# A change to a kernel

A Trainium2 kernel in raw Bass. Each change is traced through the code before it is run; then its result is given, and at the end why.

## The inputs

From the reference program:

~~~python
kernel_name = 'mk_vit_tower_d1_tok_img1024_r4_1ed54f'
~~~

The reference program's inputs, by name, type and shape:

~~~text
x: float32 [64, 3, 224, 224]
L0_tok_W: float32 [768, 256]
L0_attn_in_w: float32 [256, 256]
L0_attn_in_b: float32 [256]
L0_attn_mod_w1: float32 [256, 1024]
L0_attn_mod_b1: float32 [1024]
L0_attn_mod_w2: float32 [1024, 256]
L0_attn_mod_b2: float32 [256]
L0_attn_kernel: float32 [256, 64]
L0_attn_out_w: float32 [256, 256]
L0_attn_out_b: float32 [256]
L0_ffn_base_W: float32 [256, 256]
L0_ffn_base_b: float32 [256]
L0_ffn_shared_A: float32 [16, 256]
L0_ffn_shared_B: float32 [256, 16]
L0_ffn_routed_A: float32 [6, 16, 256]
L0_ffn_routed_B: float32 [6, 256, 16]
L0_ffn_router_W: float32 [6, 256]
L0_ffn_router_b: float32 [6]
~~~

## The kernel

This version passes the check below. Parts that the changes do not touch are left out, as marked.

~~~python
from collections import namedtuple
from contextlib import ExitStack
import numpy as np
import concourse.bass as bass
from concourse import mybir
F32 = mybir.dt.float32
F32R = mybir.dt.float32r
I32 = mybir.dt.int32
ACT = mybir.ActivationFunctionType
ALU = mybir.AluOpType
AX_X = mybir.AxisListType.X
P = 128
# ... lines 13 to 15 left out
FLAT = CHANNELS * PATCH * PATCH
DIM = 256
HID = 1024
TAPS = 64
EXPERTS, RANK = 6, 16
ROUTED = EXPERTS * RANK
# ... lines 22 to 28 left out
KT = FLAT // P
DH = DIM // P
HC = HID // P
HALF = N_TOK // 2
NF = HALF + 1
NFP = NF + 1
BANK = 512
TILE = 128
TILES = 3
N_TILES = IMAGES * N_TOK // TILE
ROUNDS = GROUPS + 1
H_SLOTS = 12
X1_RING = 2 * GT
Y_TILES = 5
Y_RING = Y_TILES * TILE
CHUNK = 2
# ... lines 45 to 73 left out
def tower_program(nc: bass.Bass, x_first, x_second, x_rest, tok_w, in_w, w1, w2, taps_t, out_w, base_wt,
# ... lines 75 to 77 left out
    with ctx:
        def sb(name, shape, dt=F32):
            return ctx.enter_context(nc.sbuf_tensor(name, shape, dt))
        def sem(name):
            return ctx.enter_context(nc.semaphore(name))
        def pair(name, shape):
            return sb(name + "_h", shape, F32R), sb(name + "_l", shape, F32R)
        tokw_h, tokw_l = pair("tokw", [P, KT, DIM])
        inw_h, inw_l = pair("inw", [P, DH, DIM])
        w1_h, w1_l = pair("w1", [P, DH, HID])
# ... lines 88 to 102 left out
        patches = sb("patches", [P, KT, TILES * TILE])
        patches_h, patches_l = pair("patches", [P, KT, TILES * TILE])
        h_sb = sb("h_sb", [P, H_SLOTS, DIM])
# ... lines 106 to 117 left out
        y_h, y_l = pair("y", [P, DH, Y_RING])
# ... lines 119 to 122 left out
        gate_small = sb("gate_small", [P, 8, TILES])
# ... lines 124 to 138 left out
        round_room = gate_room(TILES, gate_wide, gate_small, gate_cmp, rank_thr, router_bias, gated)
# ... lines 140 to 146 left out
        y_sin = prod[:, :, :].rearrange("p a n -> p (a n)")[:, 0:DH * PAIR * NF]\
            .rearrange("p (m i t) -> p m i t", m=DH, i=PAIR)
        rotating = ctx.enter_context(nc.psum_tensor("rotating", [P, 3, BANK], F32))
        turn = ctx.enter_context(nc.psum_tensor("turn", [P, 2, BANK], F32))
        rows_ps = ctx.enter_context(nc.psum_tensor("rows_ps", [P, 3, BANK], F32))
        rows_flat = rows_ps[:, :, :].rearrange("p b n -> p (b n)")
        round_routes = rows_ps[:, :, DIM:WIDE]
        last_base = (rotating[:, 0], rotating[:, 1], turn[:, 0])
        last_routes = turn[:, 1, 0:LAST_TILES * ROUTE_COLS].rearrange("p (t c) -> p t c", t=LAST_TILES)
        last_gated_h, last_gated_l = y_h[0:ROUTED + 1, 0, :], y_l[0:ROUTED + 1, 0, :]
        inverted = turn[:, :, :].rearrange("p m (i x t) -> p m i x t", i=PAIR, x=2)
        def bank(i, use):
            return rotating[:, (USES * i + use) % 3]
        tok_w_in = [sem(f"tok_w_in{n}") for n in range(KT // CHUNK)]
        first_in = [sem(f"first_in{n}") for n in range(KT // CHUNK)]
        second_in = sem("second_in")
        weight_in = {n: sem(n + "_in") for n in ("in_w", "w1", "w2", "dft", "route", "out_w", "routedb", "base")}
        ident_in = sem("ident_in")
        setup_in = sem("setup_in")
        out_bias_in = sem("out_bias_in")
        const_in = sem("const_in")
# ... lines 168 to 173 stand in the diff
        tok_w_hi = sem("tok_w_hi")
# ... lines 175 to 183 stand in the diff
        pe_embed = sem("pe_embed")
        pe_turn_x1 = sem("pe_turn_x1")
        pe_in = sem("pe_in")
        pe_w1 = sem("pe_w1")
# ... lines 188 to 196 left out
        act_patches_hi = sem("act_patches_hi")
        act_norm1 = sem("act_norm1")
# ... lines 199 to 202 left out
        act_gelu_hi = sem("act_gelu_hi")
        act_fold_hi = sem("act_fold_hi")
        act_y_sin = sem("act_y_sin")
        act_y_hi = sem("act_y_hi")
# ... lines 207 to 212 stand in the diff
        gelu_lo_late = sem("gelu_lo_late")
        dve_mod = sem("dve_mod")
        dve_fold_lo = sem("dve_fold_lo")
        dve_spec = sem("dve_spec")
# ... lines 217 to 228 left out
        out_v = out.rearrange("(n p) d -> p n d", p=TILE)
        blocks = lambda w: w.rearrange("(k p) n -> p k n", p=P)
# ... lines 231 to 238 left out
        tokw_wait = [place(flat_prod, 0, CHUNK, DIM), place(flat_prod, CHUNK * DIM, CHUNK, DIM),
                     place(flat_spec, 0, CHUNK, DIM)]
        second_wait = h_sb[:, H_SLOTS - KT:H_SLOTS, :]
        second_h = gelu_h[:, :, :].rearrange("p k t -> p (k t)")[:, 0:KT * DIM].rearrange("p (k t) -> p k t", k=KT)
        second_l = gelu_l[:, :, :].rearrange("p k t -> p (k t)")[:, 0:KT * DIM].rearrange("p (k t) -> p k t", k=KT)
        taps = flat_gelu[0:TAPS, HID:HID + DIM]
        tap_mats = flat_gelu[0:TAPS, HID + DIM:HID + DIM + 2 * NF].rearrange("p (c f) -> p c f", c=2)
        shared_a_sb = flat_fold[0:RANK, 2 * DIM:3 * DIM]
        shared_bt_sb = flat_proj[0:RANK, 2 * DIM:3 * DIM]
        dft_wait = flat_mod[0:NF, 2 * DIM:2 * DIM + 2 * NF].rearrange("p (c f) -> p c f", c=2)
        base_wait = place(flat_prod, 0, DH, DIM)
        w1_v, w2_v = blocks(w1), blocks(w2)
        half = HID // 2
        splits = {
            "in_w": [(blocks(in_w), place(flat_proj, 0, DH, DIM), inw_h[:, :, :], inw_l[:, :, :])],
            "w1": [(w1_v[:, 0, :], flat_gelu[:, 0:HID], w1_h[:, 0, :], w1_l[:, 0, :]),
                   (w1_v[:, 1, 0:half], flat_mod[:, 0:half], w1_h[:, 1, 0:half], w1_l[:, 1, 0:half]),
                   (w1_v[:, 1, half:HID], flat_fold[:, 0:half], w1_h[:, 1, half:HID], w1_l[:, 1, half:HID])],
# ... lines 257 to 259 left out
            "dft": [(None, dft_wait, dft_h[:, :, 0:NF], dft_l[:, :, 0:NF])],
            "route": [(blocks(route_w), place(flat_prod, 3 * DIM, DH, ROUTE_COLS), wide_h[:, :, DIM:WIDE],
                       wide_l[:, :, DIM:WIDE])],
            "out_w": [(blocks(out_w), place(flat_spec, 0, DH, DIM), outw_h[:, :, :], outw_l[:, :, :])],
            "routedb": [(routed_bt, flat_prod[0:ROUTED + 1, 2 * DIM:3 * DIM], routedb_h[:, :], routedb_l[:, :])],
            "base": [(blocks(base_wt), base_wait, wide_h[:, :, 0:DIM], wide_l[:, :, 0:DIM])],
        }
        ORDER = list(splits)
        SETUP_LOADS, CONST_LOADS = 5, 5
        block = ctx.enter_context(nc.Block())
        @block.sync
        def _(sp):
            def weight(n):
                for src, waiting, hi, lo in splits[n]:
# ... lines 274 to 281 stand in the diff
            def store(d):
                tiles = output_tiles(d)
                sp.wait_ge(dve_result, d + 1)
                slot = tiles[0] % H_SLOTS
                sp.dma_start(out_v[:, tiles[0]:tiles[-1] + 1, :], h_sb[:, slot:slot + len(tiles), :])\
# ... lines 287 to 292 stand in the diff
            sp.dma_start(out_bias[:, :], out_bias_d).then_inc(out_bias_in, 16)
            weight("in_w")
            sp.dma_start(taps, taps_t).then_inc(setup_in, 16)
            sp.dma_start(tap_mats[:, 0, :], cos_tap_d).then_inc(setup_in, 16)
            sp.dma_start(tap_mats[:, 1, :], sin_tap_d).then_inc(setup_in, 16)
            sp.dma_start(shared_a_sb, shared_a).then_inc(setup_in, 16)
            sp.dma_start(shared_bt_sb, shared_bt).then_inc(setup_in, 16)
# ... lines 300 to 302 left out
            sp.dma_start(biases[:, :], biases_d).then_inc(const_in, 16)
            sp.dma_start(inverse[:, 0, :], cos_inv_d).then_inc(const_in, 16)
            sp.dma_start(inverse[:, 1, :], sin_inv_d).then_inc(const_in, 16)
            sp.dma_start(rank_thr[:, :], rank_thr_d).then_inc(const_in, 16)
            sp.dma_start(router_bias[:, :], router_bias_d).then_inc(const_in, 16)
            sp.dma_start(dft_wait[:, 0, :], cos_fwd_d).then_inc(weight_in["dft"], 16)
            sp.dma_start(dft_wait[:, 1, :], sin_fwd_d).then_inc(weight_in["dft"], 16)
            sp.wait_ge(tok_w_lo, KT // CHUNK)
            for n in ("route", "out_w", "routedb", "base"):
                weight(n)
            for i in range(1, GROUPS):
                if i + 2 < ROUNDS:
                    load_patches(i + 2)
                else:
                    sp.wait_ge(pool_patches_lo, KT * (ROUNDS - 2))
                    sp.dma_start(last_thr, last_rank_thr_d).then_inc(last_consts, 16)
                    sp.dma_start(last_bias, last_router_bias_d).then_inc(last_consts, 16)
# ... lines 320 to 325 left out
            for n, tiles in enumerate(LAST_BANKS):
                sp.wait_ge(dve_result, last + n + 1)
                at, slot = first + tiles[0], (first + tiles[0]) % H_SLOTS
                sp.dma_start(out_v[:, at:at + len(tiles), :], h_sb[:, slot:slot + len(tiles), :])\
                    .then_inc(result_out, 16)
            sp.wait_ge(result_out, 16 * (last + len(LAST_BANKS)))
        @block.gpsimd
        def _(pool):
            def split_lo(n):
                pool.wait_ge(weight_hi, ORDER.index(n) + 1)
                for src, waiting, hi, lo in splits[n]:
                    ins = pool.tensor_tensor(lo, waiting, hi.bitcast(F32), ALU.subtract)
                ins.then_inc(weight_lo, 1)
            def patches_lo(r, ks):
                for k in ks:
# ... lines 341 to 355 stand in the diff
                                   gelu_h[:, 2 * j:2 * j + 2, :].bitcast(F32), ALU.subtract)\
                    .then_inc(gelu_lo_early, 1)
            def fold(g, m):
                pool.wait_ge(dve_mod, DH * g + m + 1)
# ... lines 360 to 364 left out
                fwd = modulated[:, m, :, 1:NF]
                back = modulated[:, m, :, N_TOK - 1:N_TOK - NF:-1]
                pool.tensor_tensor(folded[:, m, 0, :, 1:NF], fwd, back, ALU.add)
                pool.tensor_copy(folded[:, m, 0, :, 0:1], modulated[:, m, :, 0:1])
                pool.tensor_tensor(folded[:, m, 1, :, 1:NF], fwd, back, ALU.subtract).then_inc(pool_fold, 1)
# ... lines 370 to 382 stand in the diff
                if i == 1:
                    for n in ORDER[3:]:
                        split_lo(n)
# ... lines 386 to 394 left out
                if i + 2 < ROUNDS:
                    patches_lo(i + 2, range(2, KT))
# ... lines 397 to 403 left out
            pool.memset(y_h[ROUTED:ROUTED + 1, 0, :].bitcast(F32), 1.0).then_inc(last_ones_row, 1)
            pool.memset(y_l[ROUTED:ROUTED + 1, 0, :].bitcast(F32), 0.0).then_inc(last_ones_row, 1)
        @block.scalar
        def _(act):
            def split_hi(n):
                act.wait_ge(weight_in[n], 32 if n == "dft" else 16 * len(splits[n]))
                if n == "base":
                    act.wait_ge(base_sum, DH)
                for src, waiting, hi, lo in splits[n]:
                    ins = act.activation(hi, waiting, ACT.Copy)
                ins.then_inc(weight_hi, 1)
            def patches_hi(r):
                act.wait_ge(patches_in, 16 * (r - 1))
                act.wait_ge(pe_embed, 2 * r)
                for k in range(KT):
                    act.activation(patches_h[:, k, :], patches[:, k, :], ACT.Copy).then_inc(act_patches_hi, 1)
            def normalise(r, e):
# ... lines 421 to 432 stand in the diff
            def x1_hi(r):
                tiles = intake_tiles(r)
                act.wait_ge(pe_turn_x1, r + 1)
                for off, at, n in ring_spans(tiles[0] * TILE, len(tiles) * TILE, X1_RING):
                    ins = act.activation(x1_h[:, :, at:at + n], turn[:, :, off:off + n], ACT.Copy)
                ins.then_inc(act_x1_hi, 1)
            def project(g):
                for m in range(DH):
                    act.wait_ge(pe_in, DH * g + m + 1)
                    if m == 0:
                        if g > 0:
                            act.wait_ge(dve_mod, DH * g)
                        else:
                            act.wait_ge(const_in, 16 * CONST_LOADS)
                    act.activation(x_proj[:, m, :], bank(g + 1, IN[m])[:, 0:GT], ACT.Identity,
                                   bias=in_bias[:, m:m + 1]).then_inc(act_in, 1)
            def gelu_tile(g, k):
# ... lines 450 to 454 left out
                elif g > 0 and k in (4, 6):
                    act.wait_ge(gelu_lo_late, 2 * (g - 1) + k // 2 - 1)
                act.activation(gelu[:, k, :], bank(g + 1, UP[k])[:, 0:GT], ACT.Gelu,
                               bias=b1_bias[:, k:k + 1]).then_inc(act_gelu, 1)
            def gelu_hi(g, j):
                act.wait_ge(act_gelu, HC * g + 2 * j + 2)
                act.activation(gelu_h[:, 2 * j:2 * j + 2, :], gelu[:, 2 * j:2 * j + 2, :], ACT.Copy)\
                    .then_inc(act_gelu_hi, 1)
            def fold_hi(g):
                act.wait_ge(pe_turn_fold, g + 1)
                act.activation(fold_h[:, :, :], turn[0:NF, :, :], ACT.Copy).then_inc(act_fold_hi, 1)
            def y_sine(g):
                for m in range(DH):
                    act.wait_ge(pe_idft, DH * g + m + 1)
                    act.activation(y_sin[:, m], inverted[:, m, :, 1, 0:NF], ACT.Copy).then_inc(act_y_sin, 1)
            def y_hi(g):
                for m in range(DH):
                    act.wait_ge(dve_y, DH * g + m + 1)
                    for off, at, n in ring_spans(g * GT, GT, Y_RING):
                        ins = act.activation(y_h[:, m, at:at + n],
                                             y[:, m].rearrange("p i t -> p (i t)")[:, off:off + n], ACT.Copy)
                    ins.then_inc(act_y_hi, 1)
            def x2_hi(d, ps, hi):
                n = len(output_tiles(d)) * TILE
                for m in range(DH):
                    act.wait_ge(pe_turn_x2, DH * d + m + 1)
                    act.activation(hi[:, m, 0:n], ps[:, m, 0:n], ACT.Copy).then_inc(act_x2_hi, 1)
            def last_normalise():
                act.wait_ge(dve_ln, LN_STEPS * (GROUPS + 3))
                for t, j in enumerate(output_tiles(GROUPS)):
                    ins = act.activation(norm1[:, t, :], h_sb[:, j % H_SLOTS, :], ACT.Identity,
                                         bias=ln_tmp[:, 1, 0, t:t + 1], scale=ln_tmp[:, 0, 0, t:t + 1])
                ins.then_inc(act_last_norm, 1)
            def last_gated_hi():
                act.wait_ge(last_ones_row, 2)
                act.wait_ge(pe_turn_gated, GROUPS)
                act.activation(last_gated_h[0:ROUTED, 0:BANK], rotating[0:ROUTED, 2, :], ACT.Copy)\
                    .then_inc(act_gated_hi, 1)
                act.activation(last_gated_h[0:ROUTED, BANK:BANK + TILE], turn[0:ROUTED, 1, 0:TILE], ACT.Copy)\
                    .then_inc(act_gated_hi, 1)
            def gated_hi(d, ps):
# ... lines 496 to 504 stand in the diff
                act.activation(tokw_h[:, ks, :], tokw_wait[n], ACT.Copy).then_inc(tok_w_hi, 1)
                act.wait_ge(first_in[n], 16)
                for k in range(n * CHUNK, (n + 1) * CHUNK):
                    act.activation(patches_h[:, k, :], patches[:, k, :], ACT.Copy).then_inc(act_patches_hi, 1)
            act.wait_ge(second_in, 16)
            for k in range(KT):
                act.activation(second_h[:, k, :], second_wait[:, k, :], ACT.Copy).then_inc(act_patches_hi, 1)
# ... lines 512 to 525 stand in the diff
                mid, back, tail = i - 1, i - 2, i - 3
                project(mid)
                if in_range(back):
                    fold_hi(back)
# ... lines 530 to 543 left out
                if i == 1:
                    for n in ORDER[3:]:
# ... lines 546 to 551 left out
                normalise(i + 1, i + 1)
                x1_hi(i + 1)
                if in_range(back):
                    x2_hi(back, rows_ps, x2_h)
            last = GROUPS - 1
            project(last)
# ... lines 558 to 574 left out
            x2_hi(last - 1, rows_ps, x2_h)
# ... lines 576 to 579 left out
            x2_hi(last + 1, rotating, x1_h)
            gated_hi(last - 1, rotating[:, 2])
            last_gated_hi()
        @block.vector
        def _(dve):
            def first_rounds_lo():
                for n in range(KT // CHUNK):
                    ks = slice(n * CHUNK, (n + 1) * CHUNK)
# ... lines 588 to 606 stand in the diff
                for src, waiting, hi, lo in splits["w2"]:
                    ins = dve.tensor_tensor(lo, waiting, hi.bitcast(F32), ALU.subtract)
                ins.then_inc(w2_lo, 1)
            def bias_rows(n):
                return out_bias[:, :].rearrange("p (t d) -> p t d", t=1).broadcast_to([P, n, DIM])
            def keep_h(r):
                tiles = intake_tiles(r)
                if r >= 4:
# ... lines 615 to 625 stand in the diff
                    slot = tiles[1] % H_SLOTS
                    dve.tensor_tensor(h_sb[:, slot:slot + 2, :],
                                      rows_flat[:, DIM:3 * DIM].rearrange("p (t d) -> p t d", t=2),
                                      bias_rows(2), ALU.add).then_inc(dve_h, 1)
            def stats1(r):
# ... lines 631 to 640 stand in the diff
                    ins = dve.bn_stats(bn[:, 1 if r == 1 else 0, t, :], ps)
                return ins
            def stats2(d, which):
                dve.wait_ge(dve_h2, 2 * d + 2)
                for t, j in enumerate(output_tiles(d)):
                    ins = dve.bn_stats(bn[:, which, t, :], h_sb[:, j % H_SLOTS, :])
                return ins
            def layer_norm_scales(e, stats, norms, n, meanwhile=None):
# ... lines 649 to 657 left out
                link(dve.tensor_reduce(mean_m2, bn[:, norms, 0:n].rearrange("p w t (x f) -> p w t f x", x=2)
                                       [:, :, :, 1:3, :], AX_X, ALU.add), wait=False)
                diff, within, between = tmp(12), tmp(13), tmp(14)
                link(dve.tensor_tensor(diff, bn[:, norms, 0:n, 1], bn[:, norms, 0:n, 4], ALU.subtract))
                link(dve.tensor_scalar(within, mean_m2[:, :, :, 1], 1.0 / DIM, LN_EPS, ALU.mult, ALU.add),
# ... lines 663 to 666 left out
                link(dve.tensor_tensor(v, within, between, ALU.add))
                guess, r1, r = tmp(3), tmp(6), tmp(0)
                link(dve.tensor_scalar(guess.bitcast(I32), v.bitcast(I32), -0.5, RSQRT_MAGIC, ALU.mult, ALU.add))
# ... lines 670 to 686 left out
            def normalise(d, norm, which):
                for t, j in enumerate(output_tiles(d)):
                    ins = dve.tensor_scalar(norm[:, t, :], h_sb[:, j % H_SLOTS, :], ln_tmp[:, 0, which, t:t + 1],
                                            ln_tmp[:, 1, which, t:t + 1], ALU.mult, ALU.add)
                ins.then_inc(dve_norm2, 1)
# ... lines 692 to 700 left out
            def gate_range(e, routes, room):
# ... lines 702 to 719 left out
                link(dve.tensor_tensor(part, scaled, whole, ALU.subtract), wait=False)
                link(dve.tensor_scalar(power.bitcast(I32), whole, EXP_BIAS, EXP_UNIT, ALU.add, ALU.mult), wait=False)
# ... lines 722 to 739 left out
            def gate(e, routes, room):
# ... lines 741 to 756 left out
                link(dve.tensor_tensor(room.cmp[:, 0], other, own, ALU.subtract))
                flat = lambda c: room.cmp[:, c].rearrange("p t e f -> p (t e f)")
                link(dve.tensor_tensor(flat(1), flat(0), room.thr, ALU.is_gt))
                link(dve.tensor_reduce(room.wide[:, 3], room.cmp[:, 1], AX_X, ALU.add))
                link(dve.scalar_tensor_tensor(out=wide(4), in0=wide(3), scalar=1.5, in1=wide(2), op0=ALU.is_lt,
                                              op1=ALU.mult))
                link(dve.tensor_reduce(small(3), room.wide[:, 4], AX_X, ALU.add))
                link(dve.tensor_scalar(small(4), small(3), GATE_EPS, None, ALU.add))
# ... lines 765 to 773 left out
            def gelu_lo(g, j):
                dve.wait_ge(act_gelu_hi, 4 * g + j + 1)
                dve.tensor_tensor(gelu_l[:, 2 * j:2 * j + 2, :], gelu[:, 2 * j:2 * j + 2, :],
                                  gelu_h[:, 2 * j:2 * j + 2, :].bitcast(F32), ALU.subtract)\
                    .then_inc(gelu_lo_early if j < 2 else gelu_lo_late, 1)
            def modulate(g, m):
                dve.wait_ge(pe_w2, DH * g + m + 1)
                dve.wait_ge(act_in, DH * g + m + 1)
                if g > 0:
# ... lines 783 to 789 stand in the diff
            def fold_lo(g):
                dve.wait_ge(act_fold_hi, g + 1)
                dve.tensor_tensor(fold_l[:, :, :], turn[0:NF, :, :], fold_h[:, :, :].bitcast(F32),
                                  ALU.subtract).then_inc(dve_fold_lo, 1)
            def real_products(g):
# ... lines 795 to 797 left out
                dve.tensor_tensor(spec_y[0:NF, 0, :], turn[0:NF, 0, :], spec_k[:, 0, :], ALU.mult)
                dve.tensor_tensor(prod[0:NF, 0, :], turn[0:NF, 1, :], spec_k[:, 1, :], ALU.mult)
            def imaginary_products(g):
                dve.tensor_tensor(spec_y[0:NF, 1, :], turn[0:NF, 1, :], spec_k[:, 0, :], ALU.mult)
                dve.tensor_tensor(prod[0:NF, 1, :], turn[0:NF, 0, :], spec_k[:, 1, :], ALU.mult).then_inc(dve_spec, 1)
            def spectrum_of_y(g):
                dve.wait_ge(dve_spec, 3 * g + 1)
                dve.tensor_tensor(spec_y[0:NF, 0, :], spec_y[0:NF, 0, :], prod[0:NF, 0, :], ALU.subtract)\
                    .then_inc(dve_spec, 1)
                dve.tensor_tensor(spec_y[0:NF, 1, :], spec_y[0:NF, 1, :], prod[0:NF, 1, :], ALU.add)\
                    .then_inc(dve_spec, 1)
            def whole_y(g):
                for m in range(DH):
                    dve.wait_ge(act_y_sin, DH * g + m + 1)
                    dve.tensor_tensor(y[:, m, :, 0:NF], inverted[:, m, :, 0, 0:NF], y_sin[:, m], ALU.add)
                    dve.tensor_tensor(y[:, m, :, NF:N_TOK], inverted[:, m, :, 0, HALF - 1:0:-1],
                                      y_sin[:, m, :, HALF - 1:0:-1], ALU.subtract).then_inc(dve_y, 1)
            def y_lo(g):
                for m in range(DH):
                    dve.wait_ge(act_y_hi, DH * g + m + 1)
                    for off, at, n in ring_spans(g * GT, GT, Y_RING):
                        ins = dve.tensor_tensor(y_l[:, m, at:at + n],
                                                y[:, m].rearrange("p i t -> p (i t)")[:, off:off + n],
                                                y_h[:, m, at:at + n].bitcast(F32), ALU.subtract)
                    ins.then_inc(dve_y_lo, 1)
            def add_mixer(d, two, one):
# ... lines 824 to 827 left out
                dve.tensor_tensor(hs, two.rearrange("p (t d) -> p t d", t=2), hs, ALU.add).then_inc(dve_h2, 1)
                dve.wait_ge(pe_out, 2 * d + 2)
                hs = h_sb[:, slot + 2, :]
                dve.tensor_tensor(hs, one, hs, ALU.add).then_inc(dve_h2, 1)
            def x2_lo(d, ps, hi, lo):
                n = len(output_tiles(d)) * TILE
                for m in range(DH):
                    dve.wait_ge(act_x2_hi, DH * d + m + 1)
                    dve.tensor_tensor(lo[:, m, 0:n], ps[:, m, 0:n], hi[:, m, 0:n].bitcast(F32), ALU.subtract)\
                        .then_inc(dve_x2_lo, 1)
            def gated_lo(d, ps):
                n = len(output_tiles(d)) * TILE
                dve.wait_ge(act_gated_hi, d + 1)
                dve.tensor_tensor(gated_l[0:ROUTED, 0:n], ps[0:ROUTED, 0:n], gated_h[0:ROUTED, 0:n].bitcast(F32),
                                  ALU.subtract).then_inc(dve_gated_lo, 1)
            def last_gated_lo():
                dve.wait_ge(last_ones_row, 2)
                dve.wait_ge(act_gated_hi, GROUPS)
                dve.tensor_tensor(last_gated_l[0:ROUTED, 0:BANK], rotating[0:ROUTED, 2, :],
                                  last_gated_h[0:ROUTED, 0:BANK].bitcast(F32), ALU.subtract).then_inc(dve_gated_lo, 1)
                dve.wait_ge(act_gated_hi, GROUPS + 1)
                dve.tensor_tensor(last_gated_l[0:ROUTED, BANK:BANK + TILE], turn[0:ROUTED, 1, 0:TILE],
                                  last_gated_h[0:ROUTED, BANK:BANK + TILE].bitcast(F32), ALU.subtract)\
                    .then_inc(dve_gated_lo, 1)
            def last_finish():
                first = output_tiles(GROUPS - 1)[0]
                for n, tiles in enumerate(LAST_BANKS):
                    dve.wait_ge(pe_ffn, GROUPS + n)
                    slot = (first + tiles[0]) % H_SLOTS
                    hs = h_sb[:, slot:slot + len(tiles), :]
                    rows = last_base[n][:, 0:len(tiles) * DIM].rearrange("p (t d) -> p t d", d=DIM)
                    dve.tensor_tensor(hs, rows, hs, ALU.add).then_inc(dve_result, 1)
            def finish(d, rows):
                tiles = output_tiles(d)
                slot, n = tiles[0] % H_SLOTS, len(tiles)
                dve.wait_ge(pe_ffn, d + 1)
                hs = h_sb[:, slot, :]
# ... lines 865 to 879 stand in the diff
                mid, back, tail = i - 1, i - 2, i - 3
                if in_range(back):
                    fold_lo(back)
                if in_range(tail):
# ... lines 884 to 892 left out
                if in_range(tail):
                    finish(tail, rows_ps)
# ... lines 895 to 902 left out
                keep_h(i + 1)
                if in_range(back):
                    add_mixer(back, rows_ps[:, 2], bank(i, OUT)[:, 0:DIM])
                    stats = stats2(back, 1)
                layer_norm_scales(i + 1, stats, slice(0, 2 if in_range(back) else 1), 3)
                if in_range(back):
                    normalise(back, norm2, 1)
# ... lines 910 to 942 left out
            add_mixer(last, rotating[:, 1], rotating[:, 2, 0:DIM])
# ... lines 944 to 946 left out
            hs = h_sb[:, slot:slot + 2, :]
            dve.tensor_tensor(hs, rotating[:, 0].rearrange("p (t d) -> p t d", t=2), hs, ALU.add).then_inc(dve_h2, 2)
            stats = stats2(last + 1, 0)
            layer_norm_scales(GROUPS + 2, stats, slice(0, 2), 3)
            normalise(last, norm2, 1)
            gate_exp(last - 1, round_room)
            x2_lo(last, turn, x2_h, x2_l)
            x2_lo(last + 1, rotating, x1_h, x1_l)
# ... lines 955 to 958 left out
            gated_lo(last - 1, rotating[:, 2])
            gate(last, last_routes, last_room)
            finish(last - 1, rows_ps)
# ... lines 962 to 964 left out
        def _(pe):
            def mm3(ps, w_h, w_l, x_h, x_l, first, last, onto_read=False):
                pe.matmul(ps, w_h, x_h, start=first, stop=False, skip_group_check=onto_read)
                pe.matmul(ps, w_h, x_l, start=False, stop=False, skip_group_check=onto_read)
                return pe.matmul(ps, w_l, x_h, start=False, stop=last, skip_group_check=onto_read)
            def embed_block(ps, high, low, t, k):
# ... lines 971 to 993 stand in the diff
                for k in range(KT):
                    ins = embed_block(rows_flat[:, t * DIM:(t + 1) * DIM], patches_h, patches_l, t, k)
                if t > 0:
                    ins.then_inc(pe_embed, 1)
            def turn_x1(r):
                pe.wait_ge(act_norm1, r + 1)
                for m in range(DH):
                    for t in range(len(intake_tiles(r))):
                        ins = pe.transpose(turn[:, m, t * TILE:(t + 1) * TILE], norm1[:, t, m * P:(m + 1) * P],
                                           ident[:, :])
                ins.then_inc(pe_turn_x1, 1)
            def turn_x2(d, ps, norm):
                if d < GROUPS:
                    pe.wait_ge(dve_norm2, d + 1)
                for m in range(DH):
                    for t in range(len(output_tiles(d))):
                        ins = pe.transpose(ps[:, m, t * TILE:(t + 1) * TILE], norm[:, t, m * P:(m + 1) * P],
                                           ident[:, :])
                    ins.then_inc(pe_turn_x2, 1)
# ... lines 1013 to 1023 stand in the diff
                pe.wait_ge(dve_x1_lo, g + 2)
                for m in range(DH):
                    if m == 1 and g > 0:
                        pe.wait_ge(dve_mod, DH * g - 1)
                    for c in range(DH):
                        ins = mm3(bank(g + 1, IN[m])[:, 0:GT], inw_h[:, c, m * P:(m + 1) * P],
                                  inw_l[:, c, m * P:(m + 1) * P], x1_h[:, c, x1], x1_l[:, c, x1],
                                  c == 0, c == DH - 1)
                    ins.then_inc(pe_in, 1)
            def mlp_up(g, k):
                x1 = slice((g % 2) * GT, (g % 2) * GT + GT)
                for c in range(DH):
                    ins = mm3(bank(g + 1, UP[k])[:, 0:GT], w1_h[:, c, k * P:(k + 1) * P],
                              w1_l[:, c, k * P:(k + 1) * P], x1_h[:, c, x1], x1_l[:, c, x1], c == 0, c == DH - 1)
                ins.then_inc(pe_w1, 1)
            def mlp_down(g, m, cs):
                if g == 0 and m == 0:
                    pe.wait_ge(w2_lo, 1)
                for c in cs:
                    if m == 0 and c in (0, 2):
                        pe.wait_ge(gelu_lo_early, 2 * g + c // 2 + 1)
                    elif m == 0 and c in (4, 6):
                        pe.wait_ge(gelu_lo_late, 2 * g + c // 2 - 1)
                    ins = mm3(bank(g + 1, DOWN[m])[:, 0:GT], w2_h[:, c, m * P:(m + 1) * P],
# ... lines 1048 to 1051 left out
            def base_route(d, rows, hi, lo):
                pe.wait_ge(dve_x2_lo, DH * d + DH)
                for t in range(len(output_tiles(d))):
                    toks = slice(t * TILE, (t + 1) * TILE)
# ... lines 1056 to 1064 left out
            def routed(d, rows):
# ... lines 1066 to 1068 left out
                for t in range(len(output_tiles(d))):
                    toks = slice(t * TILE, (t + 1) * TILE)
# ... lines 1071 to 1073 left out
            def last_routes_products():
                pe.wait_ge(dve_x2_lo, DH * GROUPS + DH)
                for t in range(LAST_TILES):
                    hi, lo = (x2_h, x2_l) if t < 3 else (x1_h, x1_l)
                    toks = slice(t % 3 * TILE, (t % 3 + 1) * TILE)
                    for c in range(DH):
                        ins = mm3(last_routes[:, t, :], hi[:, c, toks], lo[:, c, toks], wide_h[:, c, DIM:WIDE],
# ... lines 1081 to 1085 left out
            def last_base_products():
                for t in range(LAST_TILES):
                    hi, lo = (x2_h, x2_l) if t < 3 else (x1_h, x1_l)
                    toks = slice(t % 3 * TILE, (t % 3 + 1) * TILE)
                    second = LAST_PLACES[t][1] == 1
                    for c in range(DH):
                        mm3(last_place(t), hi[:, c, toks], lo[:, c, toks], wide_h[:, c, 0:DIM], wide_l[:, c, 0:DIM],
                            c == 0 and not second, c == DH - 1, onto_read=second)
            def last_turn_gated():
                pe.wait_ge(gate_done, GROUPS)
                pe.wait_ge(dve_gated_lo, GROUPS - 1)
                for t in range(LAST_TILES):
                    ps = rotating[0:ROUTED, 2, t * TILE:(t + 1) * TILE] if t < 4 else turn[0:ROUTED, 1, 0:TILE]
                    ins = pe.transpose(ps, last_room.gated[:, t, :], ident[:, :])
                ins.then_inc(pe_turn_gated, 1)
            def last_routed():
                pe.wait_ge(dve_gated_lo, GROUPS)
                for n, tiles in enumerate(LAST_BANKS):
                    if 4 in tiles:
                        pe.wait_ge(dve_gated_lo, GROUPS + 1)
                    for t in tiles:
                        toks = slice(t * TILE, (t + 1) * TILE)
# ... lines 1108 to 1116 stand in the diff
                    for img in range(PAIR):
                        for m in range(DH):
                            c = img * DIM + m * P
                            ins = pe.transpose(turn[0:NFP, x, c:c + P], folded[:, m, x, img, :], ident[:, :])
                ins.then_inc(pe_turn_fold, 1)
            def dft(g):
                pe.wait_ge(dve_fold_lo, g + 1)
                for x in range(2):
                    ins = mm3(turn[0:NF, x, :], dft_h[:, x, 0:NF], dft_l[:, x, 0:NF], fold_h[:, x, :],
                              fold_l[:, x, :], True, True)
                ins.then_inc(pe_dft, 1)
            def inverse_dft(g):
                pe.wait_ge(dve_spec, 3 * g + 3)
                for m in range(DH):
                    for img in range(PAIR):
                        c = img * DIM + m * P
                        for x in range(2):
                            ins = pe.matmul(inverted[:, m, img, x, 0:NFP], spec_y[0:NF, x, c:c + P],
                                            inverse[:, x, :], start=True, stop=True)
                    ins.then_inc(pe_idft, 1)
            def mixer_out(tile, ps):
                toks = slice((tile % Y_TILES) * TILE, (tile % Y_TILES) * TILE + TILE)
                for c in range(DH):
                    ins = mm3(ps, y_h[:, c, toks], y_l[:, c, toks], outw_h[:, c, :], outw_l[:, c, :],
                              c == 0, c == DH - 1)
                return ins
            def mixer_tiles(d, two, one):
                tiles = output_tiles(d)
                mixer_out(tiles[0], two[:, 0:DIM])
# ... lines 1146 to 1167 stand in the diff
                if in_range(mid - 1):
                    pe.wait_ge(dve_mod, DH * mid)
                mlp_up(mid, 0)
                if in_range(back):
# ... lines 1172 to 1187 left out
                if in_range(tail):
                    routed(tail, rows_ps)
                mlp_up(mid, 7)
                if in_range(tail):
# ... lines 1192 to 1197 stand in the diff
                embed(i + 1, 1)
                if in_range(tail):
                    pe.wait_ge(dve_result, tail + 1)
                embed(i + 1, 2)
                pe.wait_ge(act_gelu, HC * mid + 6)
                if in_range(back):
                    pe.wait_ge(dve_y_lo, DH * back + DH)
                    mixer_tiles(back, rows_ps[:, 2], bank(i, OUT)[:, 0:DIM])
# ... lines 1206 to 1214 left out
                if in_range(back):
                    turn_x2(back, rows_ps, norm2)
            last = GROUPS - 1
            project(last)
            turn_fold(last - 1)
            base_route(last - 2, rows_ps, x2_h, x2_l)
# ... lines 1221 to 1289 left out
    earlier = np.tril(np.ones((EXPERTS, EXPERTS)), -1) * -TINY
# ... lines 1291 to 1344 left out
~~~

## The check

Each version is built for the chip and then run in the instruction-level simulator with its race detector on. The run must end, and the outputs must be finite and agree with the reference within bounds. A version can fail by a data race, a semaphore race, a deadlock, NaN or inf, wrong values, a read of memory that it has not written, or a refusal by the build. The simulator fills memory that was never written with NaN and refuses most reads of bytes that still belong to an earlier tile.

## Change 1, to the kernel above

~~~diff
--- before.py
+++ after.py
@@ -168,6 +168,8 @@
         last_consts = sem("last_consts")
         patches_in = sem("patches_in")
         result_out = sem("result_out")
+        clock_ones = sem("clock_ones")
+        table_zero = sem("table_zero")
         pad_zero = sem("pad_zero")
         ones_row = sem("ones_row")
         last_ones_row = sem("last_ones_row")
@@ -175,9 +177,9 @@
         weight_hi = sem("weight_hi")
         tok_w_lo = sem("tok_w_lo")
         weight_lo = sem("weight_lo")
+        inw_lo = sem("inw_lo")
         w2_lo = sem("w2_lo")
         dve_first_lo = sem("dve_first_lo")
-        pool_first_lo = sem("pool_first_lo")
         setup_mm = sem("setup_mm")
         spectrum_ready = sem("spectrum_ready")
         base_sum = sem("base_sum")
@@ -207,6 +209,7 @@
         act_x2_hi = sem("act_x2_hi")
         act_gated_hi = sem("act_gated_hi")
         dve_h = sem("dve_h")
+        dve_first_h = sem("dve_first_h")
         dve_ln = sem("dve_ln")
         dve_norm2 = sem("dve_norm2")
         dve_x1_lo = sem("dve_x1_lo")
@@ -274,8 +277,7 @@
                     sp.dma_start(waiting, src).then_inc(weight_in[n], 16)
             def load_patches(r):
                 if r == 2:
-                    sp.wait_ge(pool_first_lo, KT // 2)
-                    sp.wait_ge(dve_first_lo, KT // 2)
+                    sp.wait_ge(dve_first_lo, KT)
                 else:
                     sp.wait_ge(pool_patches_lo, KT * (r - 2))
                 sp.dma_start(patches[:, :, :], x_rest[r - 2]).then_inc(patches_in, 16)
@@ -287,6 +289,7 @@
                     .then_inc(result_out, 16)
             for n in range(KT // CHUNK):
                 ks = slice(n * CHUNK, (n + 1) * CHUNK)
+                sp.dma_start(tokw_wait[n], blocks(tok_w)[:, ks, :]).then_inc(tok_w_in[n], 16)
                 sp.dma_start(patches[:, ks, :], x_first[:, ks, :]).then_inc(first_in[n], 16)
             sp.dma_start(second_wait, x_second).then_inc(second_in, 16)
             sp.dma_start(ident[:, :], ident_d).then_inc(ident_in, 16)
@@ -341,15 +344,6 @@
                     pool.wait_ge(act_patches_hi, KT * r + k + 1)
                     pool.tensor_tensor(patches_l[:, k, :], patches[:, k, :], patches_h[:, k, :].bitcast(F32),
                                        ALU.subtract).then_inc(pool_patches_lo, 1)
-            def first_rounds_lo():
-                for k in range(0, KT, 2):
-                    pool.wait_ge(act_patches_hi, k + 1)
-                    pool.tensor_tensor(patches_l[:, k, :], patches[:, k, :], patches_h[:, k, :].bitcast(F32),
-                                       ALU.subtract).then_inc(pool_first_lo, 1)
-                for k in range(0, KT, 2):
-                    pool.wait_ge(act_patches_hi, KT + k + 1)
-                    pool.tensor_tensor(second_l[:, k, :], second_wait[:, k, :], second_h[:, k, :].bitcast(F32),
-                                       ALU.subtract).then_inc(pool_first_lo, 1)
             def gelu_lo(g, j):
                 pool.wait_ge(act_gelu_hi, 4 * g + j + 1)
                 pool.tensor_tensor(gelu_l[:, 2 * j:2 * j + 2, :], gelu[:, 2 * j:2 * j + 2, :],
@@ -370,13 +364,12 @@
             pool.memset(gated_h[ROUTED:ROUTED + 1, :].bitcast(F32), 1.0).then_inc(ones_row, 1)
             pool.memset(gated_l[ROUTED:ROUTED + 1, :].bitcast(F32), 0.0).then_inc(ones_row, 1)
             pool.wait_ge(ones_row, 2)
-            first_rounds_lo()
-            split_lo("in_w")
+            pool.memset(gate_small[:, 0, :], 0.0).then_inc(table_zero, 1)
             pool.wait_ge(dve_ln, 2 * LN_STEPS)
             split_lo("w1")
             patches_lo(2, range(KT))
             pool.wait_ge(setup_mm, 2 + DH)
-            pool.wait_ge(weight_lo, 2)
+            pool.wait_ge(weight_lo, 1)
             pool.memset(folded[:, :, :, :, :], 0.0).then_inc(pad_zero, 1)
             for i in range(1, GROUPS):
                 mid, tail = i - 1, i - 3
@@ -421,12 +414,7 @@
                 act.wait_ge(dve_ln, LN_STEPS * (e + 1))
                 which = 1 if r == 1 else 0
                 for t in range(len(intake_tiles(r))):
-                    if r == 0:
-                        ps = rows_ps[:, t, 0:DIM]
-                    elif r == 1:
-                        ps = rotating[:, t, 0:DIM]
-                    else:
-                        ps = rows_flat[:, t * DIM:(t + 1) * DIM]
+                    ps = (rotating[:, 0] if r == 1 else rows_flat)[:, t * DIM:(t + 1) * DIM]
                     ins = act.activation(norm1[:, t, :], ps, ACT.Identity, bias=ln_tmp[:, 1, which, t:t + 1],
                                          scale=ln_tmp[:, 0, which, t:t + 1])
                 ins.then_inc(act_norm1, 1)
@@ -496,9 +484,8 @@
                 n = len(output_tiles(d)) * TILE
                 act.wait_ge(pe_turn_gated, d + 1)
                 act.activation(gated_h[0:ROUTED, 0:n], ps[0:ROUTED, 0:n], ACT.Copy).then_inc(act_gated_hi, 1)
-            for n in range(KT // CHUNK):
-                ks = slice(n * CHUNK, (n + 1) * CHUNK)
-                act.dma_start(tokw_wait[n], blocks(tok_w)[:, ks, :]).then_inc(tok_w_in[n], 16)
+            act.wait_ge(table_zero, 1)
+            act.activation(gate_small[:, 1, :], gate_small[:, 0, :], ACT.Gelu)
             for n in range(KT // CHUNK):
                 ks = slice(n * CHUNK, (n + 1) * CHUNK)
                 act.wait_ge(tok_w_in[n], 16)
@@ -512,14 +499,14 @@
             split_hi("in_w")
             split_hi("w1")
             normalise(0, 0)
+            x1_hi(0)
+            normalise(1, 1)
+            x1_hi(1)
             act.wait_ge(setup_mm, 2)
             for img in range(PAIR):
                 ins = act.activation(spec_k[:, :, img * DIM:(img + 1) * DIM],
-                                     rotating[0:NF, 2, :].rearrange("p (c n) -> p c n", c=2), ACT.Copy)
+                                     rotating[0:NF, 1, :].rearrange("p (c n) -> p c n", c=2), ACT.Copy)
             ins.then_inc(spectrum_ready, 1)
-            x1_hi(0)
-            normalise(1, 1)
-            x1_hi(1)
             split_hi("w2")
             patches_hi(2)
             for i in range(1, GROUPS):
@@ -588,19 +575,23 @@
                     dve.wait_ge(tok_w_hi, n + 1)
                     dve.tensor_tensor(tokw_l[:, ks, :], tokw_wait[n], tokw_h[:, ks, :].bitcast(F32),
                                       ALU.subtract).then_inc(tok_w_lo, 1)
-                    for k in range(n * CHUNK + 1, (n + 1) * CHUNK, 2):
+                    for k in range(n * CHUNK, (n + 1) * CHUNK):
                         dve.wait_ge(act_patches_hi, k + 1)
                         dve.tensor_tensor(patches_l[:, k, :], patches[:, k, :], patches_h[:, k, :].bitcast(F32),
                                           ALU.subtract).then_inc(dve_first_lo, 1)
-                for k in range(1, KT, 2):
+                for k in range(KT):
                     dve.wait_ge(act_patches_hi, KT + k + 1)
                     dve.tensor_tensor(second_l[:, k, :], second_wait[:, k, :], second_h[:, k, :].bitcast(F32),
                                       ALU.subtract).then_inc(dve_first_lo, 1)
+            def split_inw():
+                dve.wait_ge(weight_hi, ORDER.index("in_w") + 1)
+                for src, waiting, hi, lo in splits["in_w"]:
+                    dve.tensor_tensor(lo, waiting, hi.bitcast(F32), ALU.subtract).then_inc(inw_lo, 1)
             def base_sums():
                 dve.wait_ge(setup_mm, 2 + DH)
                 dve.wait_ge(weight_in["base"], 16)
                 for k in range(DH):
-                    dve.tensor_tensor(base_wait[:, k, :], rows_ps[:, 0, k * DIM:(k + 1) * DIM], base_wait[:, k, :],
+                    dve.tensor_tensor(base_wait[:, k, :], rows_ps[:, 2, k * DIM:(k + 1) * DIM], base_wait[:, k, :],
                                       ALU.add).then_inc(base_sum, 1)
             def split_w2():
                 dve.wait_ge(weight_hi, ORDER.index("w2") + 1)
@@ -615,11 +606,14 @@
                     dve.wait_ge(result_out, 16 * (r - 3))
                 if r == 0:
                     dve.wait_ge(out_bias_in, 16)
-                    dve.wait_ge(pe_embed, 2)
-                    dve.tensor_tensor(h_sb[:, 0:3, :], rows_ps[:, :, 0:DIM], bias_rows(3), ALU.add)
+                    dve.wait_ge(act_norm1, 1)
+                    dve.tensor_tensor(h_sb[:, 0:3, :], rows_flat[:, 0:3 * DIM].rearrange("p (t d) -> p t d", t=3),
+                                      bias_rows(3), ALU.add).then_inc(dve_first_h, 1)
                 elif r == 1:
-                    dve.wait_ge(pe_embed, 4)
-                    dve.tensor_tensor(h_sb[:, 3:5, :], rotating[:, 0:2, 0:DIM], bias_rows(2), ALU.add)
+                    dve.wait_ge(out_bias_in, 16)
+                    dve.wait_ge(act_norm1, 2)
+                    dve.tensor_tensor(h_sb[:, 3:5, :], rotating[:, 0].rearrange("p (t d) -> p t d", t=2),
+                                      bias_rows(2), ALU.add).then_inc(dve_first_h, 1)
                 else:
                     slot = tiles[0] % H_SLOTS
                     dve.tensor_tensor(h_sb[:, slot, :], rows_flat[:, 0:DIM], out_bias[:, :], ALU.add)
@@ -631,10 +625,10 @@
                 for t in range(len(intake_tiles(r))):
                     if r == 0:
                         dve.wait_ge(pe_embed, 2)
-                        ps = rows_ps[:, t, 0:DIM]
+                        ps = rows_flat[:, t * DIM:(t + 1) * DIM]
                     elif r == 1:
                         dve.wait_ge(pe_embed, 4)
-                        ps = rotating[:, t, 0:DIM]
+                        ps = rotating[:, 0, t * DIM:(t + 1) * DIM]
                     else:
                         dve.wait_ge(pe_embed, 2 * r + (2 if t == 2 else 1))
                         ps = rows_flat[:, t * DIM:(t + 1) * DIM]
@@ -783,7 +777,7 @@
                     dve.wait_ge(pool_fold, DH * (g - 1) + m + 1)
                 elif m == 0:
                     dve.wait_ge(const_in, 16 * CONST_LOADS)
-                    dve.wait_ge(weight_lo, len(ORDER) - 1)
+                    dve.wait_ge(weight_lo, len(ORDER) - 2)
                 dve.scalar_tensor_tensor(out=modulated[:, m, :, :].rearrange("p a t -> p (a t)"),
                                          in0=bank(g + 1, DOWN[m])[:, 0:GT], scalar=b2_bias[:, m:m + 1],
                                          in1=x_proj[:, m, :], op0=ALU.add, op1=ALU.mult).then_inc(dve_mod, 1)
@@ -865,15 +859,17 @@
                 dve.tensor_tensor(hs, rows[:, 0, 0:DIM], hs, ALU.add).then_inc(dve_first_row, 1)
                 hs = h_sb[:, slot + 1:slot + n, :]
                 dve.tensor_tensor(hs, rows[:, 1:n, 0:DIM], hs, ALU.add).then_inc(dve_result, 1)
+            dve.memset(y_h[:, 0, 0:BANK].bitcast(F32), 1.0).then_inc(clock_ones, 1)
             first_rounds_lo()
-            keep_h(0)
+            split_inw()
             stats = stats1(0)
             layer_norm_scales(0, stats, slice(0, 1), 3)
-            keep_h(1)
             stats = stats1(1)
             layer_norm_scales(1, stats, slice(1, 2), 2)
             x1_lo(0)
+            keep_h(1)
             x1_lo(1)
+            keep_h(0)
             split_w2()
             base_sums()
             for i in range(1, GROUPS):
@@ -971,23 +967,22 @@
                 toks = slice(t * TILE, (t + 1) * TILE)
                 return mm3(ps, high[:, k, toks], low[:, k, toks], tokw_h[:, k, :], tokw_l[:, k, :],
                            k == 0, k == KT - 1)
-            def first_rounds():
+            def first_block(ps, high, low, t, k):
+                toks = slice(t * TILE, (t + 1) * TILE)
+                return mm3(ps[:, t * DIM:(t + 1) * DIM], high[:, k, toks], low[:, k, toks], tokw_h[:, k, :],
+                           tokw_l[:, k, :], k == 0 and t % 2 == 0, k == KT - 1, onto_read=True)
+            def first_round():
                 for k in range(KT):
                     pe.wait_ge(tok_w_lo, k // CHUNK + 1)
-                    if k % 2 == 0:
-                        pe.wait_ge(pool_first_lo, k // 2 + 1)
-                    else:
-                        pe.wait_ge(dve_first_lo, k // 2 + 1)
+                    pe.wait_ge(dve_first_lo, k + 1)
                     for t in range(3):
-                        ins = embed_block(rows_ps[:, t, 0:DIM], patches_h, patches_l, t, k)
+                        ins = first_block(rows_flat, patches_h, patches_l, t, k)
                 ins.then_inc(pe_embed, 2)
+            def second_round():
                 for k in range(KT):
-                    if k % 2 == 0:
-                        pe.wait_ge(pool_first_lo, KT // 2 + k // 2 + 1)
-                    else:
-                        pe.wait_ge(dve_first_lo, KT // 2 + k // 2 + 1)
+                    pe.wait_ge(dve_first_lo, KT + k + 1)
                     for t in range(2):
-                        ins = embed_block(rotating[:, t, 0:DIM], second_h, second_l, t, k)
+                        ins = first_block(rotating[:, 0], second_h, second_l, t, k)
                 ins.then_inc(pe_embed, 2)
             def embed(r, t):
                 pe.wait_ge(pool_patches_lo, KT * (r - 1))
@@ -1013,11 +1008,11 @@
             def spectrum_products():
                 pe.wait_ge(setup_in, 16 * SETUP_LOADS)
                 for c in range(2):
-                    pe.matmul(rotating[0:NF, 2, c * DIM:(c + 1) * DIM], tap_mats[:, c, :], taps, start=True, stop=True)\
+                    pe.matmul(rotating[0:NF, 1, c * DIM:(c + 1) * DIM], tap_mats[:, c, :], taps, start=True, stop=True)\
                         .then_inc(setup_mm, 1)
             def shared_products():
                 for k in range(DH):
-                    pe.matmul(rows_ps[:, 0, k * DIM:(k + 1) * DIM], shared_a_sb[:, k * P:(k + 1) * P],
+                    pe.matmul(rows_ps[:, 2, k * DIM:(k + 1) * DIM], shared_a_sb[:, k * P:(k + 1) * P],
                               shared_bt_sb, start=True, stop=True).then_inc(setup_mm, 1)
             def project(g):
                 x1 = slice((g % 2) * GT, (g % 2) * GT + GT)
@@ -1108,9 +1103,9 @@
                         ins = mm3(last_place(t), last_gated_h[:, toks], last_gated_l[:, toks], routedb_h[:, :],
                                   routedb_l[:, :], False, True, onto_read=True)
                     ins.then_inc(pe_ffn, 1)
-            def keep_clock(ps, n):
+            def keep_clock(ps, n, row=w1_h[:, 0, 0:BANK]):
                 for _ in range(n):
-                    pe.matmul(ps[:, 0:BANK], w1_h[:, 0, 0:P], w1_h[:, 0, 0:BANK], start=True, stop=True)
+                    pe.matmul(ps[:, 0:BANK], row[:, 0:P], row, start=True, stop=True)
             def turn_fold(g):
                 pe.wait_ge(pool_fold, DH * g + 2)
                 for x in range(2):
@@ -1146,22 +1141,32 @@
                 mixer_out(tiles[1], two[:, DIM:2 * DIM]).then_inc(pe_out, 1)
                 if len(tiles) == 3:
                     mixer_out(tiles[2], one).then_inc(pe_out, 1)
-            first_rounds()
+            ones = y_h[:, 0, 0:BANK]
+            pe.wait_ge(clock_ones, 1)
+            keep_clock(rotating[:, 2], 9, ones)
+            first_round()
+            second_round()
+            spectrum_products()
+            keep_clock(rotating[:, 2], 2, ones)
             pe.wait_ge(ident_in, 16)
-            spectrum_products()
             turn_x1(0)
             shared_products()
+            keep_clock(rotating[:, 2], 3, ones)
             pe.wait_ge(dve_x1_lo, 1)
             turn_x1(1)
+            keep_clock(rotating[:, 2], 4, ones)
             for i in range(1, GROUPS):
                 mid, back, tail = i - 1, i - 2, i - 3
                 if i == 1:
-                    pe.wait_ge(weight_lo, 2)
+                    pe.wait_ge(inw_lo, 1)
+                    pe.wait_ge(dve_first_h, 1)
+                project(mid)
+                if i == 1:
+                    pe.wait_ge(weight_lo, 1)
                     pe.wait_ge(spectrum_ready, 1)
-                project(mid)
                 if in_range(back):
                     if back == 0:
-                        pe.wait_ge(weight_lo, len(ORDER) - 1)
+                        pe.wait_ge(weight_lo, len(ORDER) - 2)
                     turn_fold(back)
                 if in_range(tail):
                     base_route(tail, rows_ps, x2_h, x2_l)
@@ -1192,6 +1197,7 @@
                     pe.wait_ge(dve_first_row, tail + 1)
                 if i == 1:
                     pe.wait_ge(base_sum, DH)
+                    pe.wait_ge(dve_first_h, 2)
                 embed(i + 1, 0)
                 if in_range(back):
                     inverse_dft(back)
~~~

### Trace

1. Hunks in order.
 - Semaphores: `clock_ones`, `table_zero`, `inw_lo`, `dve_first_h` added; `pool_first_lo` removed.
 - SP: `load_patches(2)` waits `dve_first_lo >= KT`; SP now issues the `tokw_wait` loads.
 - Pool: `first_rounds_lo` and the in_w split go; a memset of `gate_small[:, 0, :]` comes; the wait on `weight_lo` drops from 2 to 1.
 - ACT: round 0 is read from `rows_flat` and round 1 from `rotating[:, 0]`; a Gelu into `gate_small[:, 1, :]`; the spectrum is read from `rotating` bank 1, after `x1_hi(1)`.
 - DVE: takes all first-round low parts and in_w; memset of `y_h`; `keep_h(1)` and `keep_h(0)` move; `base_sums` reads `rows_ps` bank 2; `modulate` waits `len(ORDER) - 2`.
 - PE: `first_block` packs two tiles per bank; spectrum goes to bank 1, shared products to `rows_ps` bank 2; `keep_clock` on ones into `rotating` bank 2; the waits before `project(0)` and `embed(2, 0)` change.

2. Counts of the low-part semaphores. FLAT is KT*128. DVE increments `dve_first_lo` once per k, so KT after the first loop and 2*KT after the second. PE waits `k + 1` and then `KT + k + 1`; SP waits KT. One engine increments it, in order, and each value fits. Before the reload for round 2 `patches` is read by ACT and DVE only, and DVE's read of block k follows `act_patches_hi >= k + 1`, so KT covers both readers before the reload.

3. `weight_lo`. ORDER is in_w, w1, w2 (a split by that key is used), dft, route, out_w, routedb, base: 8. Pool now increments for w1 and `ORDER[3:]`, 1 + 5 = 6, which equals `len(ORDER) - 2` in `modulate` and before `turn_fold(0)`. Before, 2 + 5 = 7 equalled 8 - 1. Does the lowered pool wait still protect `folded`? Its staged contents are the w1 piece (`weight_lo >= 1`) and `shared_a_sb` (`setup_mm >= 2 + DH`). in_w is staged in `flat_proj`, whose first new writer is ACT `project(0)`, after `pe_in`, after PE's `inw_lo` wait. `splits["in_w"]` has one entry, so `inw_lo` reaches 1.

4. Does PE still wait for w1's low part? `weight_lo >= 1` now stands after `project(mid)` and before `mlp_up(mid, 0)`. `project` reads only inw and x1, covered by `inw_lo` and `dve_x1_lo`.

5. Accumulation bits in packed banks. t = 0 at columns 0:256 and t = 1 at 256:512 share rows bank 0; t = 2 is 512:768, bank 1. At k = 0 the start is set for t = 0 and t = 2. The Trainium skill's PSUM page says `first_mm` clears the whole bank's bits in the written quadrants, and a matmul without it overwrites where the bit is clear. So t = 1's first matmul overwrites, its later ones add, and no further start enters bank 0 until all k end. Round 1 with t = 0, 1 in `rotating` bank 0 is alike. Interleaved groups are passed with `onto_read=True`, the checker exemption already used for `last_base_products`. No partial sum is lost.

6. Readers of those banks. `stats1(0)` waits `pe_embed >= 2`. ACT `normalise(0, 0)` waits `dve_ln`, after the stats; DVE `keep_h(0)` waits `act_norm1 >= 1`. For round 1 `keep_h(1)` waits `act_norm1 >= 2`. Hence ACT and DVE never read one of them together: while ACT reads rows banks 0 and 1, DVE is on `rotating` bank 0 at most. PE meanwhile writes `rotating` 1 and 2, `turn`, and rows bank 2. All disjoint.

7. Who overwrites them next? `embed(2, 0)` in rows bank 0 waits `dve_first_h >= 2`. The increments come in DVE order, `keep_h(1)` then `keep_h(0)`, so 1 means `rotating` bank 0 is free and 2 means rows is free. `base_sum >= DH` frees rows bank 2.

8. Does `project(0)` write bank 1 while ACT copies the spectrum? `spectrum_ready` is waited only after `project`, and `dve_x1_lo >= 2` proves `x1_hi(1)` finished, not the following copy. `bank(1, IN[m])` is `(USES + IN[m]) % 3`; USES and IN are left out. What the printed waits give: IN[1] waits for the earlier DOWN[0] (`dve_mod, DH * g - 1`), UP[0] for DOWN[1], so IN[0], IN[1], UP[0] look like successive banks. The wait `dve_first_h >= 1` for bank 0 sits before `project`, and that for bank 1 before `mlp_up(0, 0)`, which fits IN in 2 and 0 and UP[0] in 1. Nothing printed contradicts this, but it is not proved.

9. Clock matmuls. `y_h` has Y_RING = 640 columns, so `0:BANK` fits; DVE writes all 128 partitions before `clock_ones`. `rotating` bank 2 has no reader until `project(0)`, and PE writes it in order. ACT `y_hi(0)` rewrites `y_h` only after `dve_y`, behind `act_y_sin` and `pe_idft`, so behind those matmuls. `row=w1_h[...]` keeps the old default operands.

10. Gelu warm-up. Row 0 of `gate_small` is written by Pool, and `table_zero >= 1` orders the read. Row 1's later DVE writers in `gate` come after many ACT semaphores; ScalarE is strict FIFO by the Trainium skill's PSUM page. Operands are SBUF.

11. Deadlock walk. Pool reaches its `gate_small` memset with no outside wait, ACT then splits, DVE follows, PE runs both rounds. PE at `turn_x1(0)` needs `act_norm1 >= 1`, which needs `dve_ln` from `stats1(0)`, needing `pe_embed >= 2`, already past. DVE's `stats1(1)` needs `pe_embed >= 4`, issued before `turn_x1(0)`. `x1_lo(0)` follows `x1_hi(0)`; PE's `turn_x1(1)` waits `dve_x1_lo >= 1` and `act_norm1 >= 2`; `keep_h(1)` needs only `act_norm1 >= 2`; then `x1_lo(1)`, `keep_h(0)`. The spectrum copy needs `setup_mm >= 2`, given early. `split_w2` follows ACT's w2. No cycle.

12. Removed Pool work. `patches_lo(2)` overwrites `patches_l`, which PE reads: Pool waits `dve_ln >= 2 * LN_STEPS`, behind `pe_embed >= 4`. `second_l` in `gelu_l` is rewritten only after gelu, behind PE's second round. `tokw_wait` regions are reloaded after `tok_w_lo >= KT // CHUNK`. `second_wait` is the top KT slots; `keep_h(0)` and `keep_h(1)` write slots 0 to 4 after DVE's own reads of it.

13. Weighing: counts balance, packed accumulation is sound, and moved waits match the moved banks. The riskiest new access is `project(0)` beside the spectrum copy in bank 1, with the bank numbers unprinted; the line guarding that bank is `pe.wait_ge(spectrum_ready, 1)` before `mlp_up(0, 0)`. The forecast is a pass, with a data race as the remaining risk.

Verdict before the run: it passes the check (chance of passing: 80 in 100).

### Result

The version passed the check. It also gave the right result on a Trainium2 chip.

## Why change 1 passed

A near version failed with a data race:

~~~text
PsumBankConflict: PSUM bank conflict (core 0): DVE READ(rotating) and the earlier Activation READ(rotating) both use PSUM bank 0, partitions 0-31, and nothing orders them: the earlier instruction is Activation instruction #26 and engine DVE is only synchronized with Activation instructions through #24.
Prior Instruction I-1100 : ACT Activation out=[dt.float32@norm1_set+256:[[768, 128], [1, 256]]] in=[dt.float32@rotating_set+256:[[1536, 128], [1, 256]], dt.float32@ln_tmp_set+10:[[90, 128], [1, 1]], dt.float32@ln_tmp_set+4:[[90, 128], [1, 1]], 0] func=ActivationFunctionType.Identity  update:S[act_norm1]++1
[cut]
~~~

From that version to this one:

~~~diff
--- before.py
+++ after.py
@@ -607,9 +607,10 @@
                 if r == 0:
                     dve.wait_ge(out_bias_in, 16)
-                    dve.wait_ge(pe_embed, 2)
+                    dve.wait_ge(act_norm1, 1)
                     dve.tensor_tensor(h_sb[:, 0:3, :], rows_flat[:, 0:3 * DIM].rearrange("p (t d) -> p t d", t=3),
                                       bias_rows(3), ALU.add).then_inc(dve_first_h, 1)
                 elif r == 1:
-                    dve.wait_ge(pe_embed, 4)
+                    dve.wait_ge(out_bias_in, 16)
+                    dve.wait_ge(act_norm1, 2)
                     dve.tensor_tensor(h_sb[:, 3:5, :], rotating[:, 0].rearrange("p (t d) -> p t d", t=2),
                                       bias_rows(2), ALU.add).then_inc(dve_first_h, 1)
~~~

The likeliest break was the move of `keep_h(1)` behind `x1_lo(0)`. In the earlier kernel `keep_h(1)` ran before `layer_norm_scales(1, ...)`, so ACT's `act.wait_ge(dve_ln, LN_STEPS * (e + 1))` put `normalise(1, 1)` after it. After the move, that wait no longer orders the two: DVE's `keep_h(1)` and ACT's `normalise(1, 1)` both read `rotating[:, 0]`.

The line that keeps it right is `dve.wait_ge(act_norm1, 2)`, since the last activation of `normalise(1, 1)` makes the second `act_norm1` increment.

The near version had `dve.wait_ge(pe_embed, 4)` there, which orders DVE only behind PE. Its message names Activation #26, reading `rotating_set+256` and writing `norm1_set+256`, with `update:S[act_norm1]++1`: tile 1 of round 1. DVE was synchronized only through #24, likely `x1_hi(0)`, awaited by `x1_lo(0)`. The printed part of the message does not name the DVE instruction, but the repair changes only the waits in `keep_h`, and of its two changed branches only `keep_h(1)` reads `rotating`.

The rule comes from the message: two engines on one PSUM bank and quadrant need an order, reads included. The Trainium skill's PSUM page agrees, with ScalarE-read against VectorE-read raising the collision on the chip.

For `keep_h(0)`, `act_norm1 >= 1` states the same order for the rows banks, but DVE runs it after `keep_h(1)`, whose `act_norm1 >= 2` already puts DVE behind `normalise(0, 0)`; its `pe_embed` form alone was not reported.

The trace in hindsight. The forecast was right. Step 6 decided it with "`keep_h(1)` waits `act_norm1 >= 2`", the pair that failed in the near version. Step 13 ranked another access as the riskiest.

Step 6 is false in "PE meanwhile writes `rotating` 1 and 2, `turn`, and rows bank 2": `normalise(0, 0)` needs only `pe_embed >= 2` through the stats, so `second_round` may still be writing `rotating` bank 0; that is still disjoint from rows banks 0 and 1. Step 11 is false in "`keep_h(1)` needs only `act_norm1 >= 2`": it also has `dve.wait_ge(out_bias_in, 16)`.

Step 8 rested on the unprinted USES and IN; the pass settles that doubt for the checker. Step 10's claim about the later writers in `gate` rested on left-out lines.

To carry over. When a PSUM read is moved past the point where another engine's wait ordered it, check that a new wait covers that engine's reads of the same bank, and not only the PE writes.
